# A change to a kernel

A Trainium2 kernel in Tile. Each change is traced through the code before it is run; then its result is given, and at the end why.

## The inputs

From the reference program:

~~~python
kernel_name = 'mk_flamingo_gated_d2_seqx_r4_202b23'
~~~

The reference program's inputs, by name, type and shape:

~~~text
x: float32 [16, 256, 256]
ctx_1024: float32 [16, 77, 256]
fside_BxSxS2_0: float32 [16, 256, 77]
mask_BxSxS2_ik1: int32 [16, 256, 77]
g_xattn: float32 [2]
g_ffn: float32 [2]
L0_xattn_ln1_g: float32 [256]
L0_xattn_ln1_b: float32 [256]
L0_xattn_ln2_g: float32 [256]
L0_xattn_ln2_b: float32 [256]
L0_xattn_Wq: float32 [256, 1024]
L0_xattn_Wkv: float32 [256, 2048]
L0_xattn_Wo: float32 [1024, 256]
L0_ffn_router_w: float32 [8, 256]
L0_ffn_expert_weights: float32 [8, 256, 256]
L1_xattn_wq_k: float32 [256, 256]
L1_xattn_wq_b: float32 [256]
L1_xattn_wk_k: float32 [256, 256]
L1_xattn_wk_b: float32 [256]
L1_xattn_wv_k: float32 [256, 256]
L1_xattn_wv_b: float32 [256]
L1_xattn_wo_k: float32 [256, 256]
L1_xattn_wo_b: float32 [256]
L1_ffn_Wq: float32 [256, 512]
L1_ffn_Wk: float32 [256, 512]
L1_ffn_Wv: float32 [256, 512]
L1_ffn_Wqa: float32 [256, 64]
L1_ffn_Wqb: float32 [64, 512]
L1_ffn_Wka: float32 [256, 64]
L1_ffn_Wkb: float32 [64, 512]
L1_ffn_Wg1a: float32 [256, 16]
L1_ffn_Wg1b: float32 [16, 512]
L1_ffn_bg1: float32 [512]
L1_ffn_Wg2a: float32 [256, 16]
L1_ffn_Wg2b: float32 [16, 512]
L1_ffn_bg2: float32 [512]
L1_ffn_We: float32 [256, 4]
L1_ffn_Wga: float32 [256, 64]
L1_ffn_Wgb: float32 [64, 512]
L1_ffn_norm_w: float32 [64]
L1_ffn_Wo: float32 [512, 256]
~~~

## The kernel

This version passes the check below. Parts that the changes do not touch are left out, as marked.

~~~python
from contextlib import ExitStack
import numpy as np
import concourse.bass as bass
import concourse.tile as tile
from concourse import mybir
from concourse._compat import with_exitstack
from concourse.masks import make_identity
F32 = mybir.dt.float32
I32 = mybir.dt.int32
AF = mybir.ActivationFunctionType
ALU = mybir.AluOpType
AX = mybir.AxisListType
PSUM = bass.MemoryType.PSUM
P = 128
B, S, D = 16, 256, 256
S2 = 77
EPS = 1e-5
V_LN1G, V_LN1B, V_LN2G, V_LN2B, V_QB, V_KB, V_NW, V_ONE, V_GATE, V_N = 0, 2, 4, 6, 8, 10, 12, 13, 14, 18
def bc(ap, shape, *axes):
    for a in axes:
        ap = ap.unsqueeze(a)
    return ap.to_broadcast(list(shape))
E_MOST, R_MOST = 1e30, 1e25
# ... lines 24 to 34 stand in the diff
    with tc.tile_pool(name="flag", bufs=1) as fp:
        check = {n: fp.tile(shape, F32, tag=n, name=n) for n, shape in (
            ("esum", [P, 2 * S]), ("rsum", [P, S]), ("most", [P, 2 * B]), ("uneven", [P, B]),
            ("gates", [P, 2 * B]), ("second", [P, 4]), ("logs", [P, 2 * B]),
            ("rows", [P, 2, 8]), ("rsum2", [P, 2 * B]), ("rsum0", [P, 8 * B]))}
        for x in check.values():
            nc.gpsimd.memset(x, 0.0)
        bad = check["bad"] = fp.tile([1, 1], I32, tag="bad", name="bad")
        layers(tc, t, out, check)
        with tc.If(nc.values_load(bad[0:1, 0:1], min_val=0, max_val=P,
                                  skip_runtime_bounds_check_because="a count of partitions") > 0):
            layers(tc, t, out, None)
@with_exitstack
def layers(ctx: ExitStack, tc: tile.TileContext, t, out, check):
    nc = tc.nc
    fast = check is not None
    cp = ctx.enter_context(tc.tile_pool(name="const", bufs=1))
    st = ctx.enter_context(tc.tile_pool(name="stats", bufs=4))
    io = ctx.enter_context(tc.tile_pool(name="io", bufs=3))
    def const(name, shape, dtype=F32):
        return cp.tile(list(shape), dtype, tag=name, name=name)
    xs, cs = [None] * B, [None] * B
    def load_x(b):
        xs[b] = const(f"x{b}", [P, 2, D])
# ... lines 59 to 62 left out
    def load_w(name, rows, cols, pool=cp):
        w = pool.tile([P, rows // P, cols], F32, tag=name, name=name)
        src = t[name].rearrange("(k p) f -> p k f", p=P)
# ... lines 66 to 69 left out
    s0, s12, s1 = (ctx.enter_context(ExitStack()) for _ in range(3))
    w0 = s0.enter_context(tc.tile_pool(name="s0w", bufs=1))
    w12 = s12.enter_context(tc.tile_pool(name="s12w", bufs=1, side="right"))
    ws1 = s1.enter_context(tc.tile_pool(name="s1w", bufs=1, side="right"))
# ... lines 74 to 81 left out
    vec = const("vec", [P, V_N])
# ... lines 83 to 95 left out
    prio = const("prio", [P, 8])
    nc.sync.dma_start(out=prio, in_=t["prio"])
    wq2, wk2, wv2, wo2 = (load_w(n, D, D, w12) for n in ("wq2", "wk2", "wv2", "wo2"))
    if fast:
        both, own, pmask = (w12.tile(shape, F32, tag=n, name=n) for n, shape in (
            ("both", [P, 2, D]), ("own", [P, 2, 32]), ("pmask", [P, 2])))
        before, offs = (ws1.tile(shape, F32, tag=n, name=n) for n, shape in (
            ("before", [P, P]), ("offs", [P, 2, 2, 8])))
        gbo = const("gbo", [P, D])
        for n, x in (("both", both), ("own", own), ("pmask", pmask), ("before", before),
# ... lines 106 to 113 left out
    make_identity(nc, ident)
    nhalf = const("nhalf", [P, 16])
    nc.gpsimd.memset(nhalf, -0.5)
    ones = const("ones", [P, P])
    nc.gpsimd.memset(ones, 1.0)
    gate = const("gate", [P, 4])
# ... lines 120 to 138 stand in the diff
        rs = st.tile([P, 2, 2], F32, tag="rs", name="rs")
        bst = st.tile([P, 2, 6], F32, tag="bst", name="bst")
        for i in range(n):
            dve.bn_stats(bst[:p, i, :], src[:, i, :])
        for i in range(n):
            dve.bn_aggr(mv[:p, i, :], bst[:p, i, :])
        pool.tensor_scalar(rs[:p, 0, :n], mv[:p, :n, 1], 1.0, EPS, ALU.mult, ALU.add)
        pool.tensor_tensor(rs[:p, 0, :n], rs[:p, 0, :n], nhalf[:p, :n], ALU.pow)
        return mv, rs
    def normed(dst, src, mv, rs, p=P, n=2):
        dve.scalar_tensor_tensor(rs[:p, 1, :n], mv[:p, :n, 0], -1.0, rs[:p, 0, :n], ALU.mult, ALU.mult)
        for i in range(n):
            act.activation(dst[:, i, :], src[:, i, :], AF.Identity, bias=rs[:p, 1, i:i + 1],
                           scale=rs[:p, 0, i:i + 1])
# ... lines 153 to 177 stand in the diff
        with ExitStack() as sx:
            w1 = sx.enter_context(tc.tile_pool(name="s0w1", bufs=1, reuse_waits="tile"))
            w2 = sx.enter_context(tc.tile_pool(name="s0w2", bufs=2, reuse_waits="tile"))
            w3 = sx.enter_context(tc.tile_pool(name="s0w3", bufs=3, reuse_waits="tile"))
            psc = sx.enter_context(tc.tile_pool(name="s0psc", bufs=2, space=PSUM, reuse_waits="tile"))
            pss = sx.enter_context(tc.tile_pool(name="s0ps", bufs=4, space=PSUM, reuse_waits="tile"))
            def bank(name):
                return pss.tile([P, 512], F32, tag="ps", name=name)
            xn, cn, kvT, v, o = {}, {}, {}, {}, {}
            def norms(b):
                y = w1.tile([P, 2, D], F32, tag="y", name="y")
                xn[b] = w2.tile([P, 2, D], F32, tag="xn", name="xn")
                cn[b] = w2.tile([S2, 1, D], F32, tag="cn", name="cn")
                layernorm(y, xs[b], P, 2)
                layernorm(xn[b], y, P, 2)
                layernorm(cn[b], cs[b].unsqueeze(1), S2, 1)
            def keys_values(b):
                kvT[b] = w2.tile([P, 2, NK], F32, tag="kvT", name="kvT")
                for k in range(2):
                    ps = bank("tr")
                    for i in range(2):
                        nc.tensor.transpose(ps[:, i * P:(i + 1) * P], xn[b][:, i, k * P:(k + 1) * P], ident)
# ... lines 200 to 217 left out
            def scores(b, m, i):
# ... lines 219 to 239 left out
                den = st.tile([P, 2], F32, tag="den", name="den")
# ... lines 241 to 244 left out
            def values(b, m, i, p, den):
# ... lines 246 to 248 left out
                for j in range(2):
# ... lines 250 to 252 left out
                    src = ps[:KC, :3 * P].rearrange("p (c q) -> p c q", c=3)
# ... lines 254 to 268 left out
                    oT = w2.tile([P, 8, P], F32, tag="oT", name="oT")
# ... lines 270 to 301 left out
        def __init__(self):
            self.pos = w12.tile([P, B, 2, 2, 2], I32, tag="pos", name="pos")
            self.rows = [tc.dram_tile([8 * ALL_ROWS, D], F32, name=f"rows{n}") for n in range(2)]
            self.out = [tc.dram_tile([8 * ROWS, D], F32, name=f"rows_out{n}") for n in range(2)]
            self.xn, self.xnT, self.mv, self.ps, self.e, self.hs, self.xw = ({} for _ in range(7))
            self.m2, self.add = {}, {}
            self.gathers = [(b, i, k) for p in range(0, B, 2) for k in range(2) for b in (p, p + 1) for i in range(2)]
# ... lines 309 to 390 left out
            at = st.tile([P, 2, 2, 2, 8], F32, tag="at", name="at")
# ... lines 392 to 415 left out
        route = Route()
# ... lines 417 to 427 left out
    def stage0_fast(bank):
        with ExitStack() as sx:
            w1 = sx.enter_context(tc.tile_pool(name="f0w1", bufs=1, reuse_waits="tile"))
            w2 = sx.enter_context(tc.tile_pool(name="f0w2", bufs=2, reuse_waits="tile"))
            psc = sx.enter_context(tc.tile_pool(name="f0psc", bufs=2, space=PSUM, reuse_waits="tile"))
# ... lines 433 to 445 left out
                xn[b] = w1.tile([P, 2, D], F32, tag="xn", name="xn")
# ... lines 447 to 512 left out
                    oT[b] = w1.tile([P, 8, S], F32, tag="oT", name="oT")
# ... lines 514 to 524 left out
                    rd = w2.tile([P, S], F32, tag="rd", name="rd")
# ... lines 526 to 547 left out
            def run(steps, b, g):
                for f, d, *a in steps.get(g, ()):
                    if 0 <= b + d < B:
                        f(b + d, *a)
# ... lines 552 to 605 left out
    if fast:
        s_banks = ctx.enter_context(ExitStack())
        pss = s_banks.enter_context(tc.tile_pool(name="f012ps", bufs=4, space=PSUM, reuse_waits="tile"))
        def shared_bank(name):
            return pss.tile([P, 512], F32, tag="ps", name=name)
# ... lines 611 to 614 left out
    w3 = ctx.enter_context(tc.tile_pool(name="s3w", bufs=1, reuse_waits="tile"))
    def c3(name, shape):
        return w3.tile(list(shape), F32, tag=name, name=name)
    weights = []
    def w3_load(name, shape, src=None):
        x = c3(name, shape)
        src = t[src or name]
# ... lines 622 to 628 left out
    wo3 = w3_load("wo3", [P, 4, D])
    dmask = w3_load("dmask", [P, 2, P if fast else 320], "smask" if fast else "dmask")
    amask = w3_load("amask", [P, 384])
    def load_weights(n):
        for x, src in weights[:n]:
# ... lines 634 to 638 left out
        xnT = pool.tile([P, 2, S], F32, tag="xnT", name="xnT")
        ps = bank("tr")
# ... lines 641 to 645 left out
    def stage1():
        with ExitStack() as sx:
            w2 = sx.enter_context(tc.tile_pool(name="s1w2", bufs=2, reuse_waits="tile"))
            w3_ = sx.enter_context(tc.tile_pool(name="s1w3", bufs=3, reuse_waits="tile"))
            pss = sx.enter_context(tc.tile_pool(name="s1ps", bufs=8, space=PSUM, reuse_waits="tile"))
            def bank(name):
                return pss.tile([P, 512], F32, tag="ps", name=name)
            def route(b):
                xn = w2.tile([P, 2, D], F32, tag="xn", name="xn")
# ... lines 655 to 676 left out
                add = st.tile([P, 2], F32, tag="add", name="add")
# ... lines 678 to 701 left out
    def stage2():
        with ExitStack() as sx:
            w2 = sx.enter_context(tc.tile_pool(name="s2w2", bufs=2, reuse_waits="tile"))
            w3_ = sx.enter_context(tc.tile_pool(name="s2w3", bufs=3, reuse_waits="tile"))
            psc = sx.enter_context(tc.tile_pool(name="s2psc", bufs=2, space=PSUM, reuse_waits="tile"))
            pss = sx.enter_context(tc.tile_pool(name="s2ps", bufs=4, space=PSUM, reuse_waits="tile"))
            def bank(name):
                return pss.tile([P, 512], F32, tag="ps", name=name)
# ... lines 710 to 716 left out
                xn = w2.tile([P, 2, D], F32, tag="xn", name="xn")
# ... lines 718 to 759 left out
                mx = st.tile([P, 16], F32, tag="mx", name="mx")
# ... lines 761 to 763 left out
                den = st.tile([P, 16], F32, tag="den", name="den")
# ... lines 765 to 791 left out
                oT = w2.tile([P, 2, P], F32, tag="oT", name="oT")
# ... lines 793 to 811 left out
    def stage1_fast(keep, prep, bank):
        with ExitStack() as sx:
            w1 = sx.enter_context(tc.tile_pool(name="f1w1", bufs=1, reuse_waits="tile"))
            w2 = sx.enter_context(tc.tile_pool(name="f1w2", bufs=2, reuse_waits="tile"))
            w3_ = sx.enter_context(tc.tile_pool(name="f1w3", bufs=3, reuse_waits="tile"))
            w4 = sx.enter_context(tc.tile_pool(name="f1w4", bufs=4, reuse_waits="tile"))
            psx = sx.enter_context(tc.tile_pool(name="f1ps", bufs=4, space=PSUM, reuse_waits="tile"))
            def own_bank(name):
                return psx.tile([P, 512], F32, tag="ps", name=name)
# ... lines 821 to 940 left out
    class Prepare:
        def __init__(self, keep, keep2, bank):
            self.pool, self.bank, self.mv, self.xn, self.xnT, self.qT = keep2, bank, {}, {}, {}, {}
            self.vd = [keep.tile([S2, 2, D], F32, tag=f"vd{n}", name=f"vd{n}") for n in range(3)]
            for x in self.vd:
                pool.memset(x, 0.0)
            self.qb = keep.tile([P, 2], F32, tag="qb", name="qb")
            dve.tensor_scalar(self.qb, vec[:, V_QB:V_QB + 2], 0.25, None, ALU.mult)
        def stats(self, b):
            self.mv[b] = moments(xs[b])
        def norm(self, b):
            self.xn[b] = self.pool.tile([P, 2, D], F32, tag="xn", name="xn")
            normed(self.xn[b], xs[b], *self.mv.pop(b))
# ... lines 954 to 958 left out
        def turn(self, b):
            x, ps = self.xn.pop(b), self.bank("tr")
            xnT = self.xnT[b] = self.pool.tile([P, 2, S], F32, tag="xnT", name="xnT")
# ... lines 962 to 964 left out
            act.copy(xnT, ps.rearrange("p (k s) -> p k s", k=2))
        def queries(self, b):
            xnT, ps = self.xnT.pop(b), self.bank("q")
            qT = self.qT[b] = self.pool.tile([P, 2, S], F32, tag="qT", name="qT")
            for c in range(2):
                for k in range(2):
                    pe.matmul(ps[:, c * S:(c + 1) * S], wq2[:, k, c * P:(c + 1) * P], xnT[:, k, :],
# ... lines 972 to 983 stand in the diff
                gps[b] = w3_.tile([S2, S], F32, tag="gp", name="gp")
                nc.sync.dma_start(out=gps[b], in_=t["gpT"][b])
            def scores(b, c):
                neg, kd, _ = ctx_side[b]
                qT = prep.qT[b]
                sc = psc.tile([P, 4, 2, S], F32, tag="sc", name="sc")
# ... lines 990 to 994 left out
                act.activation(e, sc[:S2], AF.Exp, bias=neg, accum_out=most[:S2, 2 * b + c:2 * b + c + 1])
                if c == 0:
                    gpx[b] = bank("gpx")
                    act.copy(gpx[b][:S2, :S], gps.pop(b))
            def weigh(b, c, lo, hi):
# ... lines 1000 to 1002 left out
                dve.tensor_tensor(pgs[b, c][:, lo:hi], e[:, lo:hi], bc(gp, [S2, hi - lo, 2, S], 1, 1), ALU.mult)
            def values(b, c):
                if c == 0:
                    oT[b] = w2.tile([P, 2, S], F32, tag="oT", name="oT")
# ... lines 1007 to 1014 left out
                rd = w2.tile([P, S], F32, tag="rd", name="rd")
                act.activation(rd, ps[:, S:], AF.Ln)
                act.activation(rd, rd, AF.Exp, scale=-1.0, accum_out=rsum[:, 2 * b + c:2 * b + c + 1])
                ods[b, c] = ps, rd
            def outputs(b, c):
                ps, rd = ods.pop((b, c))
                x = w2.tile([P, S], F32, tag="dr", name="dr")
                dve.tensor_tensor(x, ps[:, S:], rd, ALU.mult)
                dve.scalar_tensor_tensor(rd, x, 2.0, rd, ALU.subtract, ALU.mult)
                dve.scalar_tensor_tensor(oT[b][:, c, :], ps[:, :S], -1.0, rd, ALU.mult, ALU.mult)
            def project(b):
                ps, x = bank("proj"), oT.pop(b)
                for c in range(2):
                    for i in range(2):
                        pe.matmul(ps[:, i * D:(i + 1) * D], x[:, c, i * P:(i + 1) * P], wo2[:, c, :],
                                  start=c + i == 0, stop=c + i == 2)
                dve.scalar_tensor_tensor(xs[b], ps.rearrange("p (i d) -> p i d", i=2), gate[:, 2:3], xs[b],
                                         ALU.mult, ALU.add)
            def run(f, b, *a):
                if 0 <= b < B:
# ... lines 1035 to 1058 stand in the diff
                    load_weights(1)
            assert not weights and not route.gathers
    def stage3():
        with ExitStack() as sx:
            w1 = sx.enter_context(tc.tile_pool(name="s3w1", bufs=1, reuse_waits="tile"))
            w2 = sx.enter_context(tc.tile_pool(name="s3w2", bufs=2, reuse_waits="tile"))
            pss = sx.enter_context(tc.tile_pool(name="s3ps", bufs=8, space=PSUM, reuse_waits="tile"))
            def bank(name):
                return pss.tile([P, 512], F32, tag="ps", name=name)
            def tokens(i):
                return slice(i * P, (i + 1) * P)
            def prepare(b):
                xn = w2.tile([P, 2, D], F32, tag="xn", name="xn")
                layernorm(xn, xs[b], P, 2)
                xnT = normed_T(w2, bank, xn)
                low = w2.tile([P, 2, S], F32, tag="low", name="low")
                for c in range(2):
                    ps = bank("low")
                    for k in range(2):
                        nc.tensor.matmul(ps[:, :S], la[:, k, c * P:(c + 1) * P], xnT[:, k, :],
                                         start=k == 0, stop=k == 1)
                    if c == 0:
                        nc.vector.tensor_copy(low[:, c, :], ps[:, :S])
# ... lines 1082 to 1090 left out
                _, hot = first_max("e", e, shape)
# ... lines 1092 to 1097 left out
                hT = w2.tile([4, 2, S], F32, tag="hT", name="hT")
                nc.vector.tensor_copy(hT, ps[:4, :].rearrange("p (w s) -> p w s", w=2))
                same = bank("same")
# ... lines 1101 to 1103 left out
                same = same[:, :S].rearrange("p (i s) -> p i s", i=2)
                em = w2.tile([P, 2, 320], F32, tag="em", name="em")
# ... lines 1106 to 1110 left out
                am = w2.tile([P, 384], F32, tag="am", name="am")
# ... lines 1112 to 1115 left out
                gw = w2.tile([P, 2, 512], F32, tag="gw", name="gw")
                for i in range(2):
# ... lines 1118 to 1125 left out
                    mx = st.tile([P, 8], F32, tag="kmx", name="kmx")
# ... lines 1127 to 1129 left out
                    den = st.tile([P, 8], F32, tag="kden", name="kden")
# ... lines 1131 to 1133 left out
                    zs = []
                    lg = w1.tile([P, 3, 512], F32, tag="lg", name="lg")
# ... lines 1136 to 1162 left out
                ee = w2.tile([P, 2, 320], F32, tag="ee", name="ee")
# ... lines 1164 to 1182 left out
            def products(n, qg, kk, hx, am):
                at = w2.tile([P, 2, 384], F32, tag=f"at{n}", name=f"at{n}")
# ... lines 1185 to 1205 left out
            def finish(b, gw, o):
                ss = st.tile([P, 2, 8], F32, tag="ss", name="ss")
                sq = w1.tile([P, 2, 512], F32, tag="sq", name="sq")
# ... lines 1209 to 1216 left out
                for i in range(2):
# ... lines 1218 to 1220 left out
                    oT = w2.tile([P, 4, P], F32, tag="oT", name="oT")
# ... lines 1222 to 1224 left out
                    for m in range(4):
                        nc.tensor.matmul(ps[:, :D], oT[:, m, :], wo3[:, m, :], start=m == 0, stop=m == 3)
                    nc.vector.scalar_tensor_tensor(xs[b][:, i, :], ps[:, :D], gate[:, 3:4], xs[b][:, i, :],
                                                   ALU.mult, ALU.add)
                nc.sync.dma_start(out=out[b].rearrange("(c p) d -> p c d", p=P), in_=xs[b])
            ahead, ended = prepare(0), None
            for u in range(B):
                b, xnT, low, em, am, v, k2, gk, gw, o = ahead
                ready, done = None, []
                for m in range(4):
                    for n in range(2):
                        f = factors(m, n, xnT, low, em, k2, gk)
                        if ready is not None:
                            done.append(products(*ready, am))
# ... lines 1239 to 1241 left out
                            done = []
                    if m == 0 and ended is not None:
                        finish(*ended)
                    if m == 1 and b + 1 < B:
                        ahead = prepare(b + 1)
                done.append(products(*ready, am))
# ... lines 1248 to 1262 stand in the diff
                tc.keep_in_program_order(nc.tensor.matmul(*a, **k))
            def transpose(*a):
                tc.keep_in_program_order(nc.tensor.transpose(*a))
# ... lines 1266 to 1299 stand in the diff
                    transpose(ps[:, 64 * i:64 * i + 64], low[b][64:P, 1, tokens(i)], ident[64:P, 64:P])
                shape = [P, 2, 4]
# ... lines 1302 to 1325 stand in the diff
                matmul(same[:, 0:P], x[0:4, :P], x[0:4, :P], start=True, stop=True)
# ... lines 1327 to 1343 stand in the diff
                ps = bank("zg")
                for m in range(2):
# ... lines 1346 to 1357 stand in the diff
            ee, kq, gq, gz, e2, fq, fk, rd, at, o = {}, {}, {}, {}, {}, {}, {}, {}, {}, {}
            def keys_queries(p):
                b, m, cols = place(p)
                kq[p] = psu.tile([P, 512], F32, tag="kq", name="kq")
                for w, lo in ((wk3, 0), (wq3, S)):
                    for k in range(2):
                        matmul(kq[p][:, lo:lo + S], w[:, k, cols], xnT[b][:, k, :],
                                         start=k == 0, stop=k == 1)
            def decays(p):
                b, m, cols = place(p)
                gq[p] = psu.tile([P, 512], F32, tag="gq", name="gq")
                gz[p] = psu.tile([P, 512], F32, tag="gz", name="gz")
                for n, (ps, mask) in enumerate(((gq[p], dmask), (gz[p], em[b]))):
# ... lines 1371 to 1404 stand in the diff
                ps = psa.tile([P, 2, 512], F32, tag="sc", name="sc")
                for lo, hi, i in ((0, S, 0), (P, S, 1)):
                    for j in range(2):
                        r = slice(64 * j, 64 * j + 64)
                        matmul(ps[:, j, lo + i * P:hi + i * P], k[r, tokens(i)], q[r, lo:hi],
                                         start=True, stop=True)
# ... lines 1411 to 1424 stand in the diff
                    o[b, m // 2] = psu.tile([P, 512], F32, tag="o", name="o")
                ps, a = o[b, m // 2], at.pop(p)
                base = m % 2 * S
                for i, (lo, hi, to) in enumerate(((0, S, base), (S, 3 * P, base + P))):
                    for j in range(2):
                        h = slice((2 * m + j) * 64, (2 * m + j + 1) * 64)
                        matmul(ps[64 * j:64 * j + 64, to:base + S], v[b][:, i, h], a[:, j, lo:hi],
                                         start=i == 0, stop=i == 1)
            sq = {}
            def squares(b, mp):
                if mp == 0:
                    u_[b] = w2.tile([P, 4, S], F32, tag="u", name="u")
# ... lines 1437 to 1453 stand in the diff
                for i in range(2):
# ... lines 1455 to 1461 stand in the diff
            middle = {0: [(lows, 1)], 1: [(scaled, -1, 1)], 2: [(pairs, 1)], 3: [(scaled, 0, 0)]}
            late = {2: [(project, -1)], 3: [(vals, 1), (norm, 2)]}
            by_rows = {0: [(route, 1), (outgates, 0, 0)], 1: [(gates, 1, 0)], 2: [(gates, 1, 1)],
                       3: [(outgates, 0, 1)]}
            def run(steps, p):
# ... lines 1467 to 1475 stand in the diff
            second(0)
            factors(0)
            for p in range(last + 3):
                run(start, p)
                if p < last:
# ... lines 1481 to 1483 left out
                run(middle, p)
                if p + 1 < last:
                    decays(p + 1)
                run(late, p)
                if p < last:
                    products(p, 0)
                run(by_rows, p)
                if p + 1 < last:
                    second(p + 1)
# ... lines 1493 to 1502 left out
    def verdict(ps):
        r = st.tile([P, 10], F32, tag="vr", name="vr")
        bounds = (("esum", E_MOST), ("rsum", R_MOST), ("most", E_MOST), ("uneven", 0.5), ("second", E_MOST),
                  ("logs", E_MOST), ("gates", G_MOST),
                  ("rows", ROWS + 0.5), ("rsum2", R_MOST), ("rsum0", R_MOST))
        for n, (name, bound) in enumerate(bounds):
            dve.tensor_reduce(r[:, n:n + 1], check[name], AX.XY if name == "rows" else AX.X, ALU.max)
            dve.tensor_scalar(r[:, n:n + 1], r[:, n:n + 1], bound, None, ALU.is_lt)
        dve.tensor_reduce(r[:, 0:1], r, AX.X, ALU.min)
        dve.tensor_scalar(r[:, 0:1], r[:, 0:1], 0.0, None, ALU.is_equal)
        nc.tensor.matmul(ps[0:1, 0:1], r[:, 0:1], ones[:, 0:1], start=True, stop=True)
        dve.tensor_copy(check["bad"], ps[0:1, 0:1])
    if fast:
        with tc.tile_pool(name="ctx_side", bufs=1) as keep, tc.tile_pool(name="f12w2", bufs=2) as keep2:
# ... lines 1517 to 1532 stand in the diff
    z = np.zeros
    def cols(v):
        return v.reshape(-1, P).T
    one = z((P, 1), np.float32)
    one[[80, 112]] = 1.0
    vec = np.concatenate(
# ... lines 1539 to 1551 left out
    dmask = np.stack([np.concatenate([chunk, rest, s > u], axis=1),
                      np.concatenate([chunk, rest, s <= u], axis=1)], axis=1)
    amask = np.concatenate([s <= u, np.ones((P, P), bool), s <= u], axis=1) * np.float32(0.125)
# ... lines 1555 to 1589 left out
~~~

## The check

Each version is built for the chip and then run in the instruction-level simulator with its race detector on. The run must end, and the outputs must be finite and agree with the reference within bounds. A version can fail by a data race, a semaphore race, a deadlock, NaN or inf, wrong values, a read of memory that it has not written, or a refusal by the build. The simulator fills memory that was never written with NaN and refuses most reads of bytes that still belong to an earlier tile. Tile gives a tile its slot at its first write; tiles of one tag take their slots in the order in which the code first writes them, while other ready work may be reordered; a deadlock over slots is found when the kernel is built.

## Change 1, to the kernel above

~~~diff
--- before.py
+++ after.py
@@ -24,11 +24,12 @@
 ALL_ROWS, ROWS = B * S // 2, 5 * P
 G_MOST = 7.5
 class Pinned:
-    def __init__(self, tc, engine):
-        self.tc, self.engine = tc, engine
+    def __init__(self, tc, engine, tied=True):
+        self.tc, self.engine, self.tied = tc, engine, tied
     def __getattr__(self, name):
         def call(*a, **k):
-            return self.tc.keep_in_program_order(getattr(self.engine, name)(*a, **k))
+            x = getattr(self.engine, name)(*a, **k)
+            return self.tc.keep_in_program_order(x) if self.tied else x
         return call
 def flamingo_kernel(tc: tile.TileContext, t, out):
     nc = tc.nc
@@ -120,19 +121,20 @@
     nc.scalar.activation(gate, vec[:, V_GATE:V_GATE + 4], AF.Tanh)
     tc.keep_in_program_order(nc.scalar.preload_act_table_set("natural_log_exp_and_others"))
     dve, act, pool, pe = (Pinned(tc, x) for x in (nc.vector, nc.scalar, nc.gpsimd, nc.tensor))
+    dve3, act3, pool3 = free = [Pinned(tc, x, False) for x in (nc.vector, nc.scalar, nc.gpsimd)]
     def rsqrt_eps(out_, in_, scale, n, p=P):
-        nc.gpsimd.tensor_scalar(out_, in_, scale, EPS, ALU.mult, ALU.add)
-        nc.gpsimd.tensor_tensor(out_, out_, nhalf[:p, :n], ALU.pow)
+        pool3.tensor_scalar(out_, in_, scale, EPS, ALU.mult, ALU.add)
+        pool3.tensor_tensor(out_, out_, nhalf[:p, :n], ALU.pow)
     def layernorm(dst, src, p, n):
         bst = st.tile([P, 2, 6], F32, tag="bst", name="bst")
         mv = st.tile([P, 2, 2], F32, tag="mv", name="mv")
         rstd = st.tile([P, 2], F32, tag="rstd", name="rstd")
         for i in range(n):
-            nc.vector.bn_stats(bst[:p, i, :], src[:, i, :])
-            nc.vector.bn_aggr(mv[:p, i, :], bst[:p, i, :])
+            dve3.bn_stats(bst[:p, i, :], src[:, i, :])
+            dve3.bn_aggr(mv[:p, i, :], bst[:p, i, :])
         rsqrt_eps(rstd[:p, :n], mv[:p, :n, 1], 1.0, n, p)
         for i in range(n):
-            nc.vector.tensor_scalar(dst[:, i, :], src[:, i, :], mv[:p, i, 0:1], rstd[:p, i:i + 1],
+            dve3.tensor_scalar(dst[:, i, :], src[:, i, :], mv[:p, i, 0:1], rstd[:p, i:i + 1],
                                     ALU.subtract, ALU.mult)
     def moments(src, p=P, n=2):
         mv = st.tile([P, 2, 2], F32, tag="mv", name="mv")
@@ -153,25 +155,25 @@
     def softmax_last(pool, tag, src, shape):
         a = shape[1]
         mx = st.tile([P, a], F32, tag=tag + "mx", name=tag + "mx")
-        nc.vector.tensor_reduce(mx, src, AX.X, ALU.max)
+        dve3.tensor_reduce(mx, src, AX.X, ALU.max)
         e = pool.tile(shape, F32, tag=tag, name=tag)
-        nc.vector.tensor_tensor(e, src, bc(mx, shape, 2), ALU.subtract)
-        nc.scalar.activation(e, e, AF.Exp)
+        dve3.tensor_tensor(e, src, bc(mx, shape, 2), ALU.subtract)
+        act3.activation(e, e, AF.Exp)
         den = st.tile([P, a], F32, tag=tag + "den", name=tag + "den")
-        nc.vector.tensor_reduce(den, e, AX.X, ALU.add)
-        nc.vector.reciprocal(den, den)
-        nc.gpsimd.tensor_tensor(e, e, bc(den, shape, 2), ALU.mult)
+        dve3.tensor_reduce(den, e, AX.X, ALU.add)
+        dve3.reciprocal(den, den)
+        pool3.tensor_tensor(e, e, bc(den, shape, 2), ALU.mult)
         return e
     def first_max(tag, p, shape):
         n = shape[2]
         m = st.tile([P, shape[1]], F32, tag=tag + "m", name=tag + "m")
-        nc.vector.tensor_reduce(m, p, AX.X, ALU.max)
+        dve3.tensor_reduce(m, p, AX.X, ALU.max)
         q = st.tile(shape, F32, tag=tag + "q", name=tag + "q")
-        nc.vector.tensor_tensor(q, p, bc(m, shape, 2), ALU.is_equal)
-        nc.vector.tensor_tensor(q, q, bc(prio[:, 8 - n:], shape, 1), ALU.mult)
+        dve3.tensor_tensor(q, p, bc(m, shape, 2), ALU.is_equal)
+        dve3.tensor_tensor(q, q, bc(prio[:, 8 - n:], shape, 1), ALU.mult)
         c = st.tile([P, shape[1]], F32, tag=tag + "c", name=tag + "c")
-        nc.vector.tensor_reduce(c, q, AX.X, ALU.max)
-        nc.vector.tensor_tensor(q, q, bc(c, shape, 2), ALU.is_equal)
+        dve3.tensor_reduce(c, q, AX.X, ALU.max)
+        dve3.tensor_tensor(q, q, bc(c, shape, 2), ALU.is_equal)
         return m, q
     NK, KC = S + S2, 111
     def stage0():
@@ -972,12 +974,12 @@
                               start=k == 0, stop=k == 1)
             for c in range(2):
                 act.activation(qT[:, c, :], ps[:, c * S:(c + 1) * S], AF.Identity, bias=self.qb[:, c:c + 1], scale=0.25)
-    def stage2_fast(prep, bank):
+    def stage2_fast(prep, bank, begin):
         with ExitStack() as sx:
             w1 = sx.enter_context(tc.tile_pool(name="f2w1", bufs=1, reuse_waits="tile"))
             w2 = sx.enter_context(tc.tile_pool(name="f2w2", bufs=2, reuse_waits="tile"))
             w3_ = sx.enter_context(tc.tile_pool(name="f2w3", bufs=3, reuse_waits="tile"))
-            psc = sx.enter_context(tc.tile_pool(name="f2psc", bufs=1, space=PSUM, reuse_waits="tile"))
+            psc = sx.enter_context(tc.tile_pool(name="f2psc", bufs=1, space=PSUM, side="right", reuse_waits="tile"))
             most, rsum = check["most"], check["rsum2"]
             es, pgs, oT, gps, gpx, ods = {}, {}, {}, {}, {}, {}
             def load(b):
@@ -1035,24 +1037,33 @@
                     f(b, *a)
             load(0)
             for b in range(B + 1):
+                def early(**n):
+                    for _ in range(n.get({B - 3: "a", B - 2: "b", B - 1: "c", B: "d"}.get(b), 0)):
+                        next(begin)
                 run(load, b + 1)
                 run(scores, b, 0)
                 if b > 0:
                     run(prep.turn, b + 1)
+                else:
+                    prep.queries(1)
                 run(values, b - 1, 1)
                 run(weigh, b, 0, 0, 2)
                 run(outputs, b - 1, 1)
                 run(weigh, b, 0, 2, 4)
+                early(c=1, d=1)
                 route.next_gather()
                 run(scores, b, 1)
-                run(prep.queries, b + 1)
+                if b > 0:
+                    run(prep.queries, b + 1)
+                run(prep.norm, b + 2)
+                early(b=1, c=1, d=1)
                 run(weigh, b, 1, 0, 4)
                 run(project, b - 1)
-                run(prep.norm, b + 2)
                 route.next_gather()
                 run(values, b, 0)
                 run(outputs, b, 0)
                 run(prep.stats, b + 3)
+                early(a=1, c=1, d=1)
                 route.next_gather()
                 run(prep.spread, b + 1)
                 if 2 <= b:
@@ -1248,15 +1259,14 @@
                 values(3, *done, v, o)
                 ended = b, gw, o
             finish(*ended)
-    def stage3_fast():
+    def stage3_fast(early_bank):
         with ExitStack() as sx:
-            w1 = sx.enter_context(tc.tile_pool(name="f3w1", bufs=1, reuse_waits="tile"))
-            w2 = sx.enter_context(tc.tile_pool(name="f3w2", bufs=2, reuse_waits="tile"))
-            psa = sx.enter_context(tc.tile_pool(name="f3psa", bufs=1, space=PSUM, reuse_waits="tile"))
-            psu = sx.enter_context(tc.tile_pool(name="f3psu", bufs=1, space=PSUM, reuse_waits="tile"))
-            pss = sx.enter_context(tc.tile_pool(name="f3ps", bufs=2, space=PSUM, reuse_waits="tile"))
+            w0 = w1 = sx.enter_context(tc.tile_pool(name="f3w0", bufs=1, side="right", reuse_waits="tile"))
+            pss = None
+            def of(b):
+                return w1 if b % 2 else w0
             def bank(name):
-                return pss.tile([P, 512], F32, tag="ps", name=name)
+                return pss.tile([P, 512], F32, tag="ps", name=name) if pss else early_bank(name)
             def tokens(i):
                 return slice(i * P, (i + 1) * P)
             def matmul(*a, **k):
@@ -1266,34 +1276,33 @@
             halves = w1.tile([P, P], F32, tag="halves", name="halves")
             nc.sync.dma_start(out=halves, in_=t["halves"])
             eps = w1.tile([P, 1], F32, tag="eps", name="eps")
-            nc.gpsimd.memset(eps, EPS)
+            pool3.memset(eps, EPS)
             wo = w1.tile([P, 4, D], F32, tag="wo", name="wo")
-            nc.vector.tensor_scalar(wo, wo3, vec[:, V_NW:V_NW + 1], None, ALU.mult)
             hots = [w1.tile([P, 2, 36], F32, tag=f"hot{n}", name=f"hot{n}") for n in range(2)]
             for h in hots:
-                nc.gpsimd.memset(h, 0.0)
+                pool3.memset(h, 0.0)
             xn, xnT, low, lg, hT, em, am = {}, {}, {}, {}, {}, {}, {}
             v, gw, u_, oT = {}, {}, {}, {}
             def norm(b):
                 pool.tensor_tensor(xs[b], xs[b], bc(gbo, [P, 2, D], 1), ALU.add)
-                xn[b] = w1.tile([P, 2, D], F32, tag="xn", name="xn")
+                xn[b] = w0.tile([P, 2, D], F32, tag="xn", name="xn")
                 layernorm(xn[b], xs[b], P, 2)
             def turn(b):
-                xnT[b] = w2.tile([P, 2, S], F32, tag="xnT", name="xnT")
+                xnT[b] = of(b).tile([P, 2, S], F32, tag="xnT", name="xnT")
                 ps = bank("tr")
                 for k in range(2):
                     for i in range(2):
                         transpose(ps[:, (2 * k + i) * P:(2 * k + i + 1) * P], xn[b][:, i, k * P:(k + 1) * P], ident)
-                nc.scalar.copy(xnT[b], ps.rearrange("p (k s) -> p k s", k=2))
+                act3.copy(xnT[b], ps.rearrange("p (k s) -> p k s", k=2))
             def lows(b):
-                low[b] = w2.tile([P, 2, S], F32, tag="low", name="low")
+                low[b] = of(b).tile([P, 2, S], F32, tag="low", name="low")
                 ps = bank("low")
                 for c in range(2):
                     for k in range(2):
                         matmul(ps[:, c * S:(c + 1) * S], la[:, k, c * P:(c + 1) * P], xnT[b][:, k, :],
                                          start=k == 0, stop=k == 1)
-                nc.vector.tensor_copy(low[b][:, 0, :], ps[:, :S])
-                nc.vector.tensor_scalar(low[b][:, 1, :], ps[:, S:], vec[:, V_ONE:V_ONE + 1], None, ALU.add)
+                dve3.tensor_copy(low[b][:, 0, :], ps[:, :S])
+                dve3.tensor_scalar(low[b][:, 1, :], ps[:, S:], vec[:, V_ONE:V_ONE + 1], None, ALU.add)
             def route(b):
                 ps = bank("rt")
                 for i in range(2):
@@ -1302,24 +1311,24 @@
                 e = softmax_last(st, "e", ps[:, :P].rearrange("p (i e) -> p i e", i=2)[:, :, 17:21], shape)
                 _, h = first_max("e", e, shape)
                 both = hots[b % 2]
-                nc.gpsimd.tensor_copy(both[:, :, 0:4], h)
-                nc.vector.tensor_tensor(both[:, :, 32:36], h, e, ALU.mult)
+                pool3.tensor_copy(both[:, :, 0:4], h)
+                dve3.tensor_tensor(both[:, :, 32:36], h, e, ALU.mult)
             def gates(b, i):
                 if i == 0:
-                    lg[b] = w2.tile([P, 2, 2, 512], F32, tag="lg", name="lg")
+                    lg[b] = of(b).tile([P, 2, 2, 512], F32, tag="lg", name="lg")
                 for n, (lo, hi) in enumerate(((64, 81), (96, 113))):
                     ps = bank("z")
                     matmul(ps, low[b][lo:hi, 1, tokens(i)], lbg[lo:hi, :], start=True, stop=True)
-                    nc.scalar.activation(lg[b][:, i, n, :], ps, AF.Exp, scale=-1.0)
-                nc.scalar.activation(lg[b][:, i], lg[b][:, i], AF.Ln, bias=1.0)
-                nc.vector.tensor_reduce(check["gates"][:, 2 * b + i:2 * b + i + 1],
+                    act3.activation(lg[b][:, i, n, :], ps, AF.Exp, scale=-1.0)
+                act3.activation(lg[b][:, i], lg[b][:, i], AF.Ln, bias=1.0)
+                dve3.tensor_reduce(check["gates"][:, 2 * b + i:2 * b + i + 1],
                                         lg[b][:, i].rearrange("p n f -> p (n f)"), AX.X, ALU.max)
             def turn_hot(b):
                 ps = bank("hT")
                 for i in range(2):
                     transpose(ps[:36, tokens(i)], hots[b % 2][:, i, :], ident)
-                hT[b] = w2.tile([36, S], F32, tag="hT", name="hT")
-                nc.vector.tensor_copy(hT[b], ps[:36, :S])
+                hT[b] = of(b).tile([36, S], F32, tag="hT", name="hT")
+                dve3.tensor_copy(hT[b], ps[:36, :S])
             def pairs(b):
                 x = hT.pop(b)
                 same, both = bank("same"), bank("both")
@@ -1327,17 +1336,17 @@
                 matmul(both[:, 0:S], x[32:36, :P], x[32:36, :], start=True, stop=True)
                 matmul(same[:, P:S], x[0:4, P:], x[0:4, P:], start=True, stop=True)
                 matmul(both[:, S:3 * P], x[32:36, P:], x[32:36, P:], start=True, stop=True)
-                em[b] = w2.tile([P, 2, P], F32, tag="em", name="em")
-                nc.vector.tensor_tensor(em[b], same[:, :S].rearrange("p (i s) -> p i s", i=2), dmask, ALU.mult)
-                am[b] = w2.tile([P, 384], F32, tag="am", name="am")
-                nc.vector.tensor_tensor(am[b], both[:, :384], amask, ALU.mult)
+                em[b] = of(b).tile([P, 2, P], F32, tag="em", name="em")
+                dve3.tensor_tensor(em[b], same[:, :S].rearrange("p (i s) -> p i s", i=2), dmask, ALU.mult)
+                am[b] = of(b).tile([P, 384], F32, tag="am", name="am")
+                dve3.tensor_tensor(am[b], both[:, :384], amask, ALU.mult)
             def vals(b):
-                v[b] = w2.tile([P, 2, 512], F32, tag="v", name="v")
+                v[b] = of(b).tile([P, 2, 512], F32, tag="v", name="v")
                 for i in range(2):
                     ps = bank("v")
                     for k in range(2):
                         matmul(ps, xnT[b][:, k, tokens(i)], wv3[:, k, :], start=k == 0, stop=k == 1)
-                    nc.scalar.copy(v[b][:, i, :], ps)
+                    act3.copy(v[b][:, i, :], ps)
             def outgates(b, i):
                 if i == 0:
                     gw[b] = w2.tile([P, 4, S], F32, tag="gw", name="gw")
@@ -1346,12 +1355,12 @@
                     matmul(ps[:, m * S:(m + 1) * S], lbg[0:64, (2 * i + m) * P:(2 * i + m + 1) * P],
                            low[b][0:64, 1, :], start=True, stop=True)
                 e = w2.tile([P, 512], F32, tag="eg", name="eg")
-                nc.scalar.activation(e, ps, AF.Exp, scale=-1.0)
+                act3.activation(e, ps, AF.Exp, scale=-1.0)
                 zs = w2.tile([P, 512], F32, tag="zs", name="zs")
-                nc.vector.tensor_copy(zs, ps)
-                nc.scalar.activation(e, e, AF.Ln, bias=1.0)
-                nc.scalar.activation(e, e, AF.Exp, scale=-1.0)
-                nc.gpsimd.tensor_tensor(gw[b][:, 2 * i:2 * i + 2, :].rearrange("p m s -> p (m s)"), zs, e, ALU.mult)
+                dve3.tensor_copy(zs, ps)
+                act3.activation(e, e, AF.Ln, bias=1.0)
+                act3.activation(e, e, AF.Exp, scale=-1.0)
+                pool3.tensor_tensor(gw[b][:, 2 * i:2 * i + 2, :].rearrange("p m s -> p (m s)"), zs, e, ALU.mult)
             def place(p):
                 b, m = p // 4, p % 4
                 return b, m, slice(m * P, (m + 1) * P)
@@ -1371,34 +1380,34 @@
                     for i in range(2):
                         matmul(ps[:, tokens(i)], lg[b][:, i, n, cols], mask[:, i, :], start=True, stop=True)
                     ee[p, n] = w2.tile([P, 2, S], F32, tag=f"ee{n}", name=f"ee{n}")
-                    nc.scalar.activation(ee[p, n][:, 0, :], ps[:, :S], AF.Exp)
-                    nc.scalar.activation(ee[p, n][:, 1, :], ps[:, :S], AF.Exp, scale=-1.0)
+                    act3.activation(ee[p, n][:, 0, :], ps[:, :S], AF.Exp)
+                    act3.activation(ee[p, n][:, 1, :], ps[:, :S], AF.Exp, scale=-1.0)
             def second(p):
                 b, m, cols = place(p)
                 matmul(gq[p][:, S:], lbk[:64, cols], low[b][:64, 0, :], start=True, stop=True)
                 matmul(gz[p][:, S:], lbk[64:P, cols], low[b][64:P, 0, :], start=True, stop=True)
                 e2[p] = w2.tile([P, S], F32, tag="e2", name="e2")
-                nc.scalar.activation(e2[p], gz.pop(p)[:, S:], AF.Exp)
+                act3.activation(e2[p], gz.pop(p)[:, S:], AF.Exp)
             def shares(p):
                 ps = bank("den")
                 for i in range(2):
                     matmul(ps[:, 2 * i:2 * i + 2], e2[p][:, tokens(i)], halves[:, 0::64],
                                      start=True, stop=True)
                 rd[p] = st.tile([P, 4], F32, tag="kden", name="kden")
-                nc.vector.tensor_tensor(check["second"], check["second"], ps[:, :4], ALU.max)
-                nc.vector.reciprocal(rd[p], ps[:, :4])
-                nc.gpsimd.tensor_tensor(check["rsum"][:, :4], check["rsum"][:, :4], rd[p], ALU.add)
+                dve3.tensor_tensor(check["second"], check["second"], ps[:, :4], ALU.max)
+                dve3.reciprocal(rd[p], ps[:, :4])
+                pool3.tensor_tensor(check["rsum"][:, :4], check["rsum"][:, :4], rd[p], ALU.add)
             def factors(p):
                 fk[p, 0] = w2.tile([P, 2, S], F32, tag="f0", name="f0")
-                nc.vector.tensor_tensor(fk[p, 0], kq.pop(p).rearrange("p (w s) -> p w s", w=2), ee.pop((p, 0)),
+                dve3.tensor_tensor(fk[p, 0], kq.pop(p).rearrange("p (w s) -> p w s", w=2), ee.pop((p, 0)),
                                         ALU.mult)
                 fq[p, 0] = fk[p, 0][:, 1, :]
                 fk[p, 0] = fk[p, 0][:, 0, :]
                 e = ee.pop((p, 1))
                 fk[p, 1] = w2.tile([P, S], F32, tag="k1", name="k1")
-                nc.gpsimd.tensor_tensor(fk[p, 1], e2[p], e[:, 0, :], ALU.mult)
+                pool3.tensor_tensor(fk[p, 1], e2[p], e[:, 0, :], ALU.mult)
                 fq[p, 1] = w2.tile([P, S], F32, tag="q1", name="q1")
-                nc.vector.tensor_tensor(fq[p, 1], gq.pop(p)[:, S:], e[:, 1, :], ALU.mult)
+                dve3.tensor_tensor(fq[p, 1], gq.pop(p)[:, S:], e[:, 1, :], ALU.mult)
             def products(p, n):
                 b, m, cols = place(p)
                 q, k = fq.pop((p, n)), fk.pop((p, n))
@@ -1411,14 +1420,14 @@
                 a = w2.tile([P, 2, 384], F32, tag=f"at{n}", name=f"at{n}")
                 if n == 0:
                     at[p] = a
-                    nc.vector.tensor_tensor(a, ps[:, :, :384], bc(amask, [P, 2, 384], 1), ALU.mult)
+                    dve3.tensor_tensor(a, ps[:, :, :384], bc(amask, [P, 2, 384], 1), ALU.mult)
                 else:
                     r = rd.pop(p)
                     for lo, hi, i in ((0, S, 0), (S, 3 * P, 1)):
                         for j in range(2):
-                            nc.vector.scalar_tensor_tensor(a[:, j, lo:hi], ps[:, j, lo:hi], r[:, 2 * i + j:2 * i + j + 1],
+                            dve3.scalar_tensor_tensor(a[:, j, lo:hi], ps[:, j, lo:hi], r[:, 2 * i + j:2 * i + j + 1],
                                                            am[b][:, lo:hi], ALU.mult, ALU.mult)
-                    nc.gpsimd.tensor_tensor(at[p], at[p], a, ALU.add)
+                    pool3.tensor_tensor(at[p], at[p], a, ALU.add)
             def values(p):
                 b, m, cols = place(p)
                 if m % 2 == 0:
@@ -1437,17 +1446,17 @@
                     oT[b] = w2.tile([P, 4, S], F32, tag="oT", name="oT")
                 ps = o.pop((b, mp))
                 sq[b, mp] = w2.tile([P, 512], F32, tag="sq", name="sq")
-                nc.scalar.activation(sq[b, mp], ps, AF.Square)
-                nc.vector.tensor_tensor(u_[b][:, 2 * mp:2 * mp + 2, :].rearrange("p m s -> p (m s)"), ps,
+                act3.activation(sq[b, mp], ps, AF.Square)
+                dve3.tensor_tensor(u_[b][:, 2 * mp:2 * mp + 2, :].rearrange("p m s -> p (m s)"), ps,
                                         gw[b][:, 2 * mp:2 * mp + 2, :].rearrange("p m s -> p (m s)"), ALU.mult)
             def scaled(b, mp):
                 ps = bank("ms")
                 matmul(ps, halves, sq.pop((b, mp)), start=True, stop=True)
                 r = w2.tile([P, 512], F32, tag="r", name="r")
-                nc.scalar.activation(r, ps, AF.Ln, bias=eps, scale=1.0 / 64,
+                act3.activation(r, ps, AF.Ln, bias=eps, scale=1.0 / 64,
                                      accum_out=check["logs"][:, 2 * b + mp:2 * b + mp + 1])
-                nc.scalar.activation(r, r, AF.Exp, scale=-0.5)
-                nc.gpsimd.tensor_tensor(oT[b][:, 2 * mp:2 * mp + 2, :].rearrange("p m s -> p (m s)"),
+                act3.activation(r, r, AF.Exp, scale=-0.5)
+                pool3.tensor_tensor(oT[b][:, 2 * mp:2 * mp + 2, :].rearrange("p m s -> p (m s)"),
                                         u_[b][:, 2 * mp:2 * mp + 2, :].rearrange("p m s -> p (m s)"), r, ALU.mult)
             def project(b):
                 ps = bank("proj")
@@ -1455,7 +1464,7 @@
                     for m in range(4):
                         matmul(ps[:, i * D:(i + 1) * D], oT[b][:, m, tokens(i)], wo[:, m, :],
                                          start=m == 0, stop=m == 3)
-                nc.vector.scalar_tensor_tensor(xs[b], ps.rearrange("p (i d) -> p i d", i=2), gate[:, 3:4], xs[b],
+                dve3.scalar_tensor_tensor(xs[b], ps.rearrange("p (i d) -> p i d", i=2), gate[:, 3:4], xs[b],
                                                ALU.mult, ALU.add)
                 nc.sync.dma_start(out=out[b].rearrange("(c p) d -> p c d", p=P), in_=xs[b])
             start = {0: [(turn, 1)], 2: [(turn_hot, 1)]}
@@ -1467,9 +1476,22 @@
                 for f, d, *a in steps.get(p % 4, ()):
                     if 0 <= p // 4 + d < B:
                         f(p // 4 + d, *a)
-            for f, *a in ((norm, 0), (turn, 0), (lows, 0), (route, 0), (gates, 0, 0), (gates, 0, 1), (turn_hot, 0),
-                          (pairs, 0), (vals, 0), (norm, 1)):
+            for x in free:
+                x.tied = True
+            yield
+            for f, *a in ((norm, 0), (turn, 0), (lows, 0), (route, 0), (gates, 0, 0), (gates, 0, 1), (vals, 0),
+                          (turn_hot, 0), (norm, 1), (pairs, 0)):
                 f(*a)
+                yield
+            for x in free:
+                x.tied = False
+            dve3.tensor_scalar(wo, wo3, vec[:, V_NW:V_NW + 1], None, ALU.mult)
+            psu = sx.enter_context(tc.tile_pool(name="f3psu", bufs=1, space=PSUM, side="right", reuse_waits="tile"))
+            yield
+            w1 = sx.enter_context(tc.tile_pool(name="f3w1", bufs=1, reuse_waits="tile"))
+            w2 = sx.enter_context(tc.tile_pool(name="f3w2", bufs=2, reuse_waits="tile"))
+            psa = sx.enter_context(tc.tile_pool(name="f3psa", bufs=1, space=PSUM, reuse_waits="tile"))
+            pss = sx.enter_context(tc.tile_pool(name="f3ps", bufs=2, space=PSUM, reuse_waits="tile"))
             last = 4 * B
             keys_queries(0)
             decays(0)
@@ -1517,16 +1539,19 @@
             prep = Prepare(keep, keep2, shared_bank)
             stage1_fast(keep, prep, shared_bank)
             s1.close()
-            stage2_fast(prep, shared_bank)
+            last_stage = stage3_fast(shared_bank)
+            next(last_stage)
+            stage2_fast(prep, shared_bank, last_stage)
+            for _ in range(3):
+                next(last_stage)
         s_banks.close()
+        for _ in last_stage:
+            pass
     else:
         stage1()
         s1.close()
         stage2()
-    s12.close()
-    if fast:
-        stage3_fast()
-    else:
+        s12.close()
         stage3()
 def _arrays(i):
     f = {k: np.asarray(v) for k, v in i.items()}
~~~

### Trace

1. The hunks in order.
- `Pinned` gains `tied`. With `tied=False` the instruction is not kept in program order.
- `dve3, act3, pool3 = free` are untied wrappers. `layernorm`, `rsqrt_eps`, `softmax_last` and `first_max` now go through them, with the same operands.
- `stage2_fast` takes `begin`. `f2psc` (tile `[P, 4, 2, S]`, 8 KiB, four banks) moves to side "right". `queries(1)` and `norm(b + 2)` move earlier, and `early` steps the generator.
- `stage3_fast` becomes a generator. `f3w0` (right, bufs 1) replaces part of `w1`/`w2`. `of(b)` alternates `w0` and a later `f3w1`. `bank` uses `early_bank` until `pss` exists. The scaling into `wo` moves, and `vals` moves before `turn_hot`, `norm(1)` before `pairs`.
- The driver starts `last_stage`, steps it, closes `s_banks`, then drains it. `s12.close()` is no longer called on the fast path before stage 3.

2. Generator count. `next(last_stage)` runs to the bare `yield`, with `tied` set true after the memsets. `early` passes `a`, `b`, `c`, `d` at b = 13, 14, 15, 16. At 13 only `early(a=1,...)` matches, so 1 step. At 14 only `early(b=1,...)`, so 1. At 15 three calls carry `c`, at 16 three carry `d`. That is 8 steps: `norm(0)` | `turn(0)` | `lows(0)`, `route(0)`, `gates(0,0)` | `gates(0,1)`, `vals(0)`, `turn_hot(0)`. The three steps after stage 2 run `norm(1)`, `pairs(0)`, and then the untie, `wo` and `psu` up to its `yield`. `for _ in last_stage` runs the rest. The ten functions and eleven steps agree, and no `StopIteration` escapes.

3. PSUM banks. During stage 2, `f012ps` holds 4 banks and `f2psc` 4, which makes 8. Is `psu` opened while `f2psc` is alive? It is opened in the eleventh step, after `stage2_fast` returned and its `ExitStack` closed. Its tags `kq`, `gq`, `gz`, `o` take 4 banks on the right. `psa` (`[P, 2, 512]`, 2 banks) and `pss` (2 banks) open after `s_banks.close()`. Again 8. The side change lets `f012ps` on the left close while `psu` stays on the right.

4. Pool nesting in SBUF. `f3w0` opens on the right after `s1.close()`, above `s12w`. `sx` closes when the generator ends, before `ctx` unwinds `s12`. `f3w1` and `f3w2` open on the left only in the final drain, after the `with ... keep, keep2` block ended. Both sides stay last-in first-out.

5. Names. `w0 = w1` at first, so `halves`, `eps`, `wo`, `hots` lie in `f3w0`. Could `of(1)` be used before `w1` is rebound? The only early call with b = 1 is `norm(1)`, which uses `w0.tile`. `w2` and `psa` are first used after they are made, since `outgates`, `decays` and `products` run only in the drain. `pss` is a local that `bank` reads through the closure, and it is replaced after the early steps.

6. Slot rotation in the split pools. Tag `xn` has one slot: `norm(0)`, `turn(0)`, `norm(1)`, later `turn(1)` at p = 0 and `norm(2)` at p = 3. Each write follows the readers of the previous tile. For `xnT`, `low`, `lg`, `hT`, `em`, `am`, `v`, tile b+2 takes tile b's slot, as two rotating buffers do. For example `lg[2]` is written from `gates(2,0)` at p = 5, while `lg[0]` is last read by `decays(3)`, issued at p = 2. `low[0]` is last read in `outgates(0,1)` at p = 3, and `lows(2)` is at p = 5.

7. Data for the early steps. `norm(0)` at b = 13 adds `gbo` to `xs[0]`; stage 2's last update of `xs[0]` is `project(0)` at b = 1. `norm(1)` comes long after `project(1)` at b = 2. Are the weights traced as loaded before the reads? `lows` reads `la`, `gates` reads `lbg` and `vals` reads `wv3`, at b = 15 and 16. `load_weights(1)` is printed under the tail of the loop that begins `if 2 <= b:`, and the list is asserted empty at the end. The used names number about nine, so one a trip from b = 2 finishes near b = 10. The list's exact length is left out. `dmask` and `amask` are read in `pairs(0)`, after the assertion.

8. Banks shared with stage 2: can an early bank wait for ever? The longest-held tile is `gpx[b]`, from `scores(b, 0)` to `weigh(b, 1, 0, 4)`. At b = 14 the order is `gpx`, `tr` of `turn(15)`, the `values(13, 1)` bank, `q` of `queries(15)`, and then `tr` of `turn(0)`, a fifth. If it takes `gpx`'s slot, PE waits for `weigh(14, 1)`. That needs the products of `scores(14, 1)` and its `Exp`, both earlier on PE and ScalarE. `turn(0)` puts nothing on VectorE, so that weigh is not behind it: no cycle.
At b = 15 `turn(16)` and `queries(16)` are guarded away. The order is `gpx`, the values bank, `low`, `rt`: four, so neither `lows` nor `route`, whose VectorE work precedes `weigh(15, 1)`, needs `gpx`'s slot. `gates(0,0)` comes after that weigh. At b = 16 there is no `gpx`. The placement explains why only `turn` sits at b = 14.

9. The reorder inside stage 2. At b = 0 `queries(1)` now precedes `scores(0, 1)`. It needs `xnT[1]`, which the old order also had without a `turn(1)` in this loop. `qT[1]` is the second buffer under `keep2`, with `bufs=2`, so `qT[0]` is untouched. `norm(b + 2)` pops `mv` written by `stats(b + 2)` one trip earlier, and the `xn` it fills follows `turn(b + 1)`. It has no result needed from `weigh` or `project`: `project(b - 1)` writes `xs[b - 1]`, `norm` reads `xs[b + 2]`.

10. Statistics tiles. `layernorm` shares tags `bst` and `mv` with `moments`, `bufs=4`. At b = 13 `mv[15]` was made at b = 12 and popped by `norm(15)` in the middle of b = 13, before `early(a=1)`. Nothing is held across the new allocations.

11. Operands. The engine methods and access patterns are unchanged by the wrapper. GpSimd handles only SBUF (`h`, `e2`, `zs`), in line with the Trainium skill's PSUM page, which denies it PSUM. The early matmuls each write one full bank at most. Pinning covers the early work on all three engines and is dropped before the long loop; data dependencies stay tracked.

12. Space. `f3w0` sums to halves 512, wo 4096, hots 576, xn, xnT, low 2048 each, lg 8192, hT 1024, em 1024, am 1536, v 4096 bytes: 27,200 plus `eps`. In stage 3 `f3w0` + `f3w1` + `f3w2` equal the old `w1` + doubled `w2`, so the growth is the unreleased `s12w`: four weights 8192, `both` 2048, `own` 256, `pmask` 8, `pos` 512, about 11 KiB. In stage 2 the growth is `f3w0`. Visible parts in stage 3 come to about 193 KiB without the `cs` tiles (16 KiB if all are constant). The `cs` allocation, `keep`'s contents and `io` are left out, so neither total can be formed. This remains the open risk.

13. Weighing. Counts, pool nesting, PSUM totals and slot orders close. The riskiest new access is `turn(0)`'s bank against a live `gpx[14]`. It is closed because `turn(0)` issues only PE transposes and `act3.copy`, neither of which `weigh(14, 1, 0, 4)` awaits. Behind it stand SBUF space and the weight schedule, partly unseen. The forecast is that the version passes, with a refusal for space as the likeliest failure.

Verdict before the run: it passes the check (chance of passing: 79 in 100).

### Result

The version passed the check.

## Why change 1 passed

A near version read memory that it had not written, or went out of bounds:

~~~text
RuntimeError: Attempt to read data for sbuf tensor wo3_7513 (id: 980) accessed memory that's potentially conflicting with
  - wq0_113 (line 65, id: 23)
~~~

From that version to this one:

~~~diff
--- before.py
+++ after.py
@@ -1279,5 +1279,4 @@
             pool3.memset(eps, EPS)
             wo = w1.tile([P, 4, D], F32, tag="wo", name="wo")
-            dve3.tensor_scalar(wo, wo3, vec[:, V_NW:V_NW + 1], None, ALU.mult)
             hots = [w1.tile([P, 2, 36], F32, tag=f"hot{n}", name=f"hot{n}") for n in range(2)]
             for h in hots:
@@ -1487,4 +1486,5 @@
             for x in free:
                 x.tied = False
+            dve3.tensor_scalar(wo, wo3, vec[:, V_NW:V_NW + 1], None, ALU.mult)
             psu = sx.enter_context(tc.tile_pool(name="f3psu", bufs=1, space=PSUM, side="right", reuse_waits="tile"))
             yield
~~~

The place that could most easily have broken is the scaling `dve3.tensor_scalar(wo, wo3, vec[:, V_NW:V_NW + 1], None, ALU.mult)`. `wo3` is one of the `w3_load` tiles. The printed `weights` list is drained by `load_weights(1)` inside `stage2_fast`, and `assert not weights and not route.gathers` closes that function. The body of `w3_load` is left out, so that it queues `wo3` there is likely, not shown.

In this version the scaling stands after the ten early functions. The third `next(last_stage)` after `stage2_fast` runs it, so the assertion has already shown the list empty. The base kernel was protected because `stage3_fast()` ran wholly after stage 2.

The near version kept the line before the generator's bare `yield`. The `next(last_stage)` before `stage2_fast` ran it. The message names a read of `wo3_7513` on bytes conflicting with `wq0_113`: no write had yet made those bytes `wo3`. Moving that one line is the whole difference.

The deciding rule comes from the check and the message: most reads of bytes that still belong to an earlier tile are refused, and this one was. Tracked dependencies cannot order a read after a load the code issues later. The near version on a chip: not run.

The trace in hindsight. The forecast was right. Step 2 places the `wo` scaling in the eleventh step, after `stage2_fast`, but no step names `wo3`'s load: step 7 checks `la`, `lbg`, `wv3`, `dmask` and `amask` only, so the deciding access was placed without being examined.

Step 6 is false at "`lows(2)` is at p=5": `middle = {0: [(lows, 1)]` gives p = 4. That is still after `outgates(0,1)` at p = 3, so the slot order holds.

Step 7's "finishes near b = 10" and step 12's "about 193 KiB" rest on left-out lines, as do the bank counts in step 8. The pass settles for this build and run the doubts over space, weight timing and a bank deadlock.

To carry over. When a stage's prologue is made to run before an earlier stage, list every tile it reads and find where each load is issued; a load drained from a queue inside the overtaken stage leaves a read that the code issues before it without a writer.
